# Order of the attention-times-V matmuls among the TensorE work of a slot

A Trainium2 kernel in raw Bass, reviewed for correctness before it was run.

## The reference

~~~python
import numpy as np
import jax
import jax.numpy as jnp
def _softmax(x, axis=-1):
    return jax.nn.softmax(x, axis=axis)
def _gelu(x):
    return jax.nn.gelu(x, approximate=True)
def _silu(x):
    return jax.nn.silu(x)
def _sigmoid(x):
    return jax.nn.sigmoid(x)
def _layernorm(x, axis=-1, eps=1e-05):
    m = jnp.mean(x, axis=axis, keepdims=True)
    v = jnp.var(x, axis=axis, keepdims=True)
    return (x - m) / jnp.sqrt(v + eps)
def _scatter_add(tgt, idx, src, axis=0):
    return tgt.at[idx].add(src)
def _segment_sum(src, seg, n):
    return jax.ops.segment_sum(src, seg, n)
kernel_name = 'mk_flamingo_gated_d1_seqx_r4_c88f54'
def setup_inputs(seed: int=0):
    np.random.seed(seed)
    _w = jnp.asarray
    def _rec_inputs():
        import jax
        import jax.numpy as jnp
        _rk = jax.random.key(seed)
        x = -0.0005207 + 1.001 * jax.random.normal(jax.random.fold_in(_rk, 1), (32, 112, 256), jnp.float32)
        _lenS = 112 - jax.random.randint(jax.random.fold_in(_rk, 7), (32,), 0, max(1, 112 // 4) + 1, jnp.int32)
        _lenS2 = 375 - jax.random.randint(jax.random.fold_in(_rk, 8), (32,), 0, max(1, 375 // 4) + 1, jnp.int32)
        _ctx_1024P = jax.random.normal(jax.random.fold_in(_rk, 11), (32, 16, 256), jnp.float32)
        _ctx_1024c = jax.random.dirichlet(jax.random.fold_in(_rk, 511), 0.3 * jnp.ones((16,), jnp.float32), (32, 375))
        _ctx_1024t = jnp.einsum('bsk,bkd->bsd', _ctx_1024c, _ctx_1024P)
        _ctx_1024t = _ctx_1024t * jax.lax.rsqrt(jnp.mean(jnp.square(_ctx_1024t)) + 1e-12) * 0.953939
        ctx_1024 = -0.000514642 + 1.00011 * (_ctx_1024t + 0.3 * jax.random.normal(jax.random.fold_in(_rk, 611), (32, 375, 256), jnp.float32))
        _g = jax.random.normal(jax.random.fold_in(_rk, 9001), (2, 1), jnp.float32)
        _g = jnp.sign(_g) * jnp.maximum(jnp.abs(_g), 1.0) + (_g == 0) * 1.0
        g_xattn = _g[0]
        g_ffn = _g[1]
        return (x, ctx_1024, g_xattn, g_ffn)
    x, ctx_1024, g_xattn, g_ffn = _rec_inputs()
    def _L0_xattn_setup():
        import jax, jax.numpy as jnp
        import numpy as np
        import math
        B, S, D, H = (1, 512, 256, 16)
        DK = D // H
        DH = 64
        LOG_T_MIN = math.log(0.1)
        LOG_T_MAX = math.log(10.0)
        def _linear(x, W, b):
            return x @ W.T + b
        key = jax.random.key(seed)
        ks = jax.random.split(key, 20)
        p = 0.02
        return {'query': jax.random.normal(ks[0], (B, S, D), jnp.float32), 'key': jax.random.normal(ks[1], (B, S, D), jnp.float32), 'value': jax.random.normal(ks[2], (B, S, D), jnp.float32), 'Wq': jax.random.normal(ks[3], (D, D), jnp.float32) * p, 'bq': jax.random.normal(ks[4], (D,), jnp.float32) * p, 'Wk': jax.random.normal(ks[5], (D, D), jnp.float32) * p, 'bk': jax.random.normal(ks[6], (D,), jnp.float32) * p, 'Wv': jax.random.normal(ks[7], (D, D), jnp.float32) * p, 'bv': jax.random.normal(ks[8], (D,), jnp.float32) * p, 'Wo': jax.random.normal(ks[9], (D, D), jnp.float32) * p, 'bo': jax.random.normal(ks[10], (D,), jnp.float32) * p, 'w1': jax.random.normal(ks[11], (DH, 3), jnp.float32) * 0.3, 'b1': jax.random.normal(ks[12], (DH,), jnp.float32) * 0.1, 'w2': jax.random.normal(ks[13], (DH, DH), jnp.float32) * 0.1, 'b2': jax.random.normal(ks[14], (DH,), jnp.float32) * 0.1, 'w3': jax.random.normal(ks[15], (1, DH), jnp.float32) * 0.1, 'b3': jnp.full((1,), (LOG_T_MIN + LOG_T_MAX) / 2, jnp.float32)}
    _L0_xattn_all = _L0_xattn_setup()
    _L0_xattn_in = {k: v for k, v in _L0_xattn_all.items() if k in ('Wq', 'bq', 'Wk', 'bk', 'Wv', 'bv', 'Wo', 'bo', 'w1', 'b1', 'w2', 'b2', 'w3', 'b3')}
    del _L0_xattn_all
    def _L0_ffn_setup():
        import jax, jax.numpy as jnp
        import numpy as np
        HIDDEN = 256
        INNER = 1024
        def _weight_quant(w):
            scale = 1.0 / jnp.clip(jnp.mean(jnp.abs(w)), 1e-05)
            wq = jnp.clip(jnp.round(w * scale), -1.0, 1.0) / scale
            return w + jax.lax.stop_gradient(wq - w)
        def _act_quant(x):
            scale = 127.0 / jnp.clip(jnp.max(jnp.abs(x), axis=-1, keepdims=True), 1e-05)
            xq = jnp.clip(jnp.round(x * scale), -128.0, 127.0) / scale
            return x + jax.lax.stop_gradient(xq - x)
        def _bitlinear(x, w):
            return jnp.einsum('bsi,oi->bso', _act_quant(x), _weight_quant(w))
        key = jax.random.key(seed)
        k0, k1, k2, k3 = jax.random.split(key, 4)
        x = jax.random.normal(k0, (4, 512, HIDDEN), dtype=jnp.float32)
        w_gate = jax.random.normal(k1, (INNER, HIDDEN), dtype=jnp.float32) / np.sqrt(HIDDEN)
        w_up = jax.random.normal(k2, (INNER, HIDDEN), dtype=jnp.float32) / np.sqrt(HIDDEN)
        w_down = jax.random.normal(k3, (HIDDEN, INNER), dtype=jnp.float32) / np.sqrt(INNER)
        return {'x': x, 'w_gate': w_gate, 'w_up': w_up, 'w_down': w_down}
    _L0_ffn_all = _L0_ffn_setup()
    _L0_ffn_in = {k: v for k, v in _L0_ffn_all.items() if k in ('w_gate', 'w_up', 'w_down')}
    del _L0_ffn_all
    return {'x': x, 'ctx_1024': ctx_1024, 'g_xattn': g_xattn, 'g_ffn': g_ffn, 'L0_xattn_Wq': _L0_xattn_in['Wq'], 'L0_xattn_bq': _L0_xattn_in['bq'], 'L0_xattn_Wk': _L0_xattn_in['Wk'], 'L0_xattn_bk': _L0_xattn_in['bk'], 'L0_xattn_Wv': _L0_xattn_in['Wv'], 'L0_xattn_bv': _L0_xattn_in['bv'], 'L0_xattn_Wo': _L0_xattn_in['Wo'], 'L0_xattn_bo': _L0_xattn_in['bo'], 'L0_xattn_w1': _L0_xattn_in['w1'], 'L0_xattn_b1': _L0_xattn_in['b1'], 'L0_xattn_w2': _L0_xattn_in['w2'], 'L0_xattn_b2': _L0_xattn_in['b2'], 'L0_xattn_w3': _L0_xattn_in['w3'], 'L0_xattn_b3': _L0_xattn_in['b3'], 'L0_ffn_w_gate': _L0_ffn_in['w_gate'], 'L0_ffn_w_up': _L0_ffn_in['w_up'], 'L0_ffn_w_down': _L0_ffn_in['w_down']}
def reference(x, ctx_1024, g_xattn, g_ffn, L0_xattn_Wq, L0_xattn_bq, L0_xattn_Wk, L0_xattn_bk, L0_xattn_Wv, L0_xattn_bv, L0_xattn_Wo, L0_xattn_bo, L0_xattn_w1, L0_xattn_b1, L0_xattn_w2, L0_xattn_b2, L0_xattn_w3, L0_xattn_b3, L0_ffn_w_gate, L0_ffn_w_up, L0_ffn_w_down):
    import jax
    import jax.numpy as jnp
    def _L0_xattn_ref(query, key, value, Wq, bq, Wk, bk, Wv, bv, Wo, bo, w1, b1, w2, b2, w3, b3):
        import jax, jax.numpy as jnp
        import numpy as np
        import math
        B, S, D, H = (1, 512, 256, 16)
        DK = D // H
        DH = 64
        LOG_T_MIN = math.log(0.1)
        LOG_T_MAX = math.log(10.0)
        def _linear(x, W, b):
            return x @ W.T + b
        b, sq, d = query.shape
        sk = key.shape[1]
        h, dk = (H, DK)
        Q = _linear(query, Wq, bq).reshape(b, sq, h, dk).transpose(0, 2, 1, 3)
        K = _linear(key, Wk, bk).reshape(b, sk, h, dk).transpose(0, 2, 1, 3)
        V = _linear(value, Wv, bv).reshape(b, sk, h, dk).transpose(0, 2, 1, 3)
        qk = jnp.einsum('bhqd,bhkd->bhqk', Q, K)
        scores = qk / math.sqrt(dk)
        mean_sim = scores.mean(axis=(-2, -1))
        max_sim = scores.max(axis=-1).mean(axis=-1)
        probs = jax.nn.softmax(scores, axis=-1)
        entropy_proxy = jnp.var(probs, axis=-1, ddof=1).mean(axis=-1)
        feats = jnp.stack([mean_sim, max_sim, entropy_proxy], axis=-1)
        hidden = jax.nn.gelu(_linear(feats, w1, b1), approximate=False)
        hidden = jax.nn.gelu(_linear(hidden, w2, b2), approximate=False)
        log_t = jnp.clip(_linear(hidden, w3, b3), LOG_T_MIN, LOG_T_MAX)
        t = jnp.exp(log_t)[..., None]
        attn_scores = qk / (2.0 * t)
        attn = jax.nn.softmax(attn_scores, axis=-1)
        attn = jnp.nan_to_num(attn, nan=0.0)
        out = jnp.einsum('bhqk,bhkd->bhqd', attn, V)
        out = out.transpose(0, 2, 1, 3).reshape(b, sq, d)
        return _linear(out, Wo, bo)
    def _L0_ffn_ref(x, w_gate, w_up, w_down):
        import jax, jax.numpy as jnp
        import numpy as np
        HIDDEN = 256
        INNER = 1024
        def _weight_quant(w):
            scale = 1.0 / jnp.clip(jnp.mean(jnp.abs(w)), 1e-05)
            wq = jnp.clip(jnp.round(w * scale), -1.0, 1.0) / scale
            return w + jax.lax.stop_gradient(wq - w)
        def _act_quant(x):
            scale = 127.0 / jnp.clip(jnp.max(jnp.abs(x), axis=-1, keepdims=True), 1e-05)
            xq = jnp.clip(jnp.round(x * scale), -128.0, 127.0) / scale
            return x + jax.lax.stop_gradient(xq - x)
        def _bitlinear(x, w):
            return jnp.einsum('bsi,oi->bso', _act_quant(x), _weight_quant(w))
        gate = jax.nn.silu(_bitlinear(x, w_gate))
        up = _bitlinear(x, w_up)
        return _bitlinear(gate * up, w_down)
    x = x + jnp.tanh(g_xattn[0]) * _L0_xattn_ref(_layernorm(x, axis=-1), ctx_1024, ctx_1024, L0_xattn_Wq, L0_xattn_bq, L0_xattn_Wk, L0_xattn_bk, L0_xattn_Wv, L0_xattn_bv, L0_xattn_Wo, L0_xattn_bo, L0_xattn_w1, L0_xattn_b1, L0_xattn_w2, L0_xattn_b2, L0_xattn_w3, L0_xattn_b3)
    x = x + jnp.tanh(g_ffn[0]) * _L0_ffn_ref(_layernorm(x, axis=-1), L0_ffn_w_gate, L0_ffn_w_up, L0_ffn_w_down)
    return x
_drawn_inputs = setup_inputs
def setup_inputs(seed=0):
    import zlib
    import numpy as np
    out = dict(_drawn_inputs(seed))
    spreads = {}
    factors = {'L0_xattn_Wq': 8.0,
     'L0_xattn_bq': 8.0,
     'L0_xattn_Wk': 8.0,
     'L0_xattn_bk': 8.0,
     'L0_xattn_bv': 8.0,
     'L0_xattn_bo': 3.462,
     'L0_xattn_w1': 8.0,
     'L0_xattn_b1': 8.0,
     'L0_xattn_w2': 8.0,
     'L0_xattn_b2': 8.0,
     'L0_xattn_w3': 8.0}
    for name, (base, spread) in spreads.items():
        noise = np.random.default_rng([zlib.crc32(name.encode()), seed]).standard_normal(out[name].shape)
        drawn = base * np.exp(spread * noise) if base else spread * noise
        out[name] = jnp.asarray(drawn.astype(out[name].dtype))
    for name, factor in factors.items():
        out[name] = (out[name] * factor).astype(out[name].dtype)
    return out
~~~

## The kernel before

This version passed the check below.

Parts that the change does not touch are left out, as marked.

~~~python
import math
from contextlib import ExitStack
import concourse.bass as bass
from concourse import mybir
F32 = mybir.dt.float32
BF16 = mybir.dt.bfloat16
ALU = mybir.AluOpType
ACT = mybir.ActivationFunctionType
AX = mybir.AxisListType
B, SQ, SK, D = 32, 112, 375, 256
H, DK = 16, 16
P = 128
C = D // P
HG = P // DK
KC = 3
KR = P
KEYS = [min(KR, SK - c * KR) for c in range(KC)]
SKP = KC * KR
VW = 32
F = 1024
FC = F // P
DH = 64
LOG_T_MIN, LOG_T_MAX = math.log(0.1), math.log(10.0)
EPS = 1e-5
ROUND = 1.5 * 2.0 ** 23
FLT_MAX = 3.4028234663852886e38
TWO_ONES = 1.0 + 0x3F80 / 2.0 ** 23
PARTS = 3
K_STACK = [0, 1, 2, 0, 1, 0]
STACK = len(K_STACK) * DK
MROW = STACK
SLOTS = 8
RING = 4
KRING = 6
CRING = 6
VRING = 3
SRING = 8
K_AHEAD = 2
Q_AHEAD = 2
V_LAG = 2
BACK = 26
O_LAG = 4
P_LAG = 5
LN_GROUPS = [(0, 1), (1, 4), (4, 10)]
HOMED = 4
LN2 = math.log(2.0)
TILES = B * SQ // P
GROUP = 2
EARLY_TILES = 22
EARLY_GROUPS = EARLY_TILES // GROUP
HRING, XRING, T_LAG, Y_LAG, YRING = 4, 8, 2, 5, 4
ON_DVE = 6
XSC_MIN = 1e-5 * math.sqrt(EPS)
GROUPS = TILES // GROUP
TAIL = SLOTS * B + 2
def gated_block(nc, x_d, ctx_d, cst, out_d):
    qbounce = nc.dram_tensor("qbounce", (KRING, PARTS, DK * H, SQ), BF16).ap()
    x2_d = nc.dram_tensor("x2_dram", (B, SQ, D), F32).ap()
# ... lines 59 to 61 left out
    with es:
        def sb(name, shape, dt=F32):
            return es.enter_context(nc.sbuf_tensor(name, shape, dt))
        def ps(name, shape, dt=F32):
            return es.enter_context(nc.psum_tensor(name, shape, dt))
        def sem(name):
            return es.enter_context(nc.semaphore(name))
# ... lines 69 to 105 left out
        LN_REST = LN_GROUPS[-1][1]
        PAIRS = (B - LN_REST) // 2
# ... lines 108 to 111 left out
        FW = D * F // P
# ... lines 113 to 151 left out
        RIDE, RIDE_H, RIDE_G = SK, H // 4 * SQ, H // 4 * SQ + 2 * H
# ... lines 153 to 158 left out
        OT_AT, XT_AT = 2, 0
        V_AT = {6: (0, V_LAG), 7: (1, V_LAG), 0: (2, V_LAG + 1)}
        V_COPY_AT = {7: (0, V_LAG), 0: (1, V_LAG + 1), 1: (2, V_LAG + 1)}
# ... lines 162 to 212 left out
        WEIGHTS = 11
        PRP_ONES, PRP_ROWS, PRP_LN2, PRP_VA = 1, 3, 4, 4 + VRING
        WQ, IDB, TGBO, W1B = 2, 3, 4, 7
        WRAW_AT, ABS_AT, TOT_AT, VA_AT = (6, 0, 3), (13, 7, 10), 14, 19
        SCALE_AT, LEVELS_AT, SCALED = (18, 15, 16), (21, 16, 18), (3, 1, 2)
        PAIR_AT, PAIR_BN, PAIR_AGGR, ROWS_AT = 2, 8, 9, 9
        TN_TOT, TN_SCALE, TN_TGD = 2, 3, 4
        LN_DONE = 4 * len(LN_GROUPS)
        LN_VPE, LN_ALL = LN_DONE + 1, LN_DONE + 2
        LN_AT, LN_SQRT_AT, LN_RSTD_AT = (None, -16, -6), (None, -13, -4), (None, None, -4)
        FIRST_STACK, X2_AT = -10, -8
        REST_VAR, REST_SQRT, REST_RSTD = PAIR_AT + 3 * PAIRS + 5, PAIR_AT + 3 * PAIRS + 6, PAIR_AT + 3 * PAIRS + 8
# ... lines 225 to 233 left out
        ORDER = ["V2", "Q", "K0", "OP", "K1", "OB", "V0", "V1"]
        OF = {"Q": Q_AHEAD, "V0": -V_LAG, "V1": -V_LAG, "V2": -V_LAG - 1, "OP": -P_LAG, "K0": K_AHEAD, "K1": K_AHEAD, "OB": -O_LAG}
        FIRST, FIRST_KEYS = 2, {-16: (0, 0), -14: (0, 1), -12: (1, 0), -10: (1, 1)}
# ... lines 237 to 259 left out
        BETWEEN = {SLOTS * (B + 3) + 4: 0, SLOTS * (B + 3) + 6: 1, SLOTS * (B + 3) + 7: 2, SLOTS * (B + 4) + 1: 3, SLOTS * (B + 4) + 3: 4, SLOTS * (B + 4) + 5: 5, SLOTS * (B + 5) + 6: 6}
        X_AT, SQ_AT = TAIL, 7
        VAR_AT, SQRT_AT, RSTD_AT, RSTD_LATE = SLOTS * B + 6, SLOTS * B + 7, SLOTS * (B + 3) + 2, 18
        LATE_AT = {8: EARLY_GROUPS, 11: EARLY_GROUPS + 1, 14: EARLY_GROUPS + 2}
# ... lines 264 to 912 left out
                if t == REST_SQRT:
                    act.wait_ge(s_ln, LN_VPE)
                    root(LN_REST, B)
                if t == SQRT_AT:
                    act.wait_ge(s_ln2, 1)
                    nc.scalar.activation(sdev2[:, 0:EARLY_TILES], vpe2[:, 0:EARLY_TILES], ACT.Sqrt).then_inc(s_sq2, 1)
                if p == 0 and pair_of(n - 1):
                    act.wait_ge(s_h3, (n - 1) // 2)
                    if n > 3:
                        act.wait_ge(s_ltx, (n - 1) // 2 - 1)
                    nc.scalar.activation(lt[:, :], t_h3, ACT.Identity, bias=b3[:, 0:1]).then_inc(s_lt, 1)
                if p == 2 and pair_of(n - 1):
                    if n == 3:
                        act.wait_ge(s_prp, PRP_LN2)
                    act.wait_ge(s_ltx, (n - 1) // 2)
                    r0 = (n - 3) % RING
                    nc.scalar.activation(ct[:, r0:r0 + 2].rearrange("p b h -> p (b h)"), ltc[:, :], ACT.Exp, scale=-1.0, bias=ln2[:, 0:1]).then_inc(s_c, 1)
                if p == 2 and 0 <= n - 1 < B:
                    b = n - 1
                    act.wait_ge(s_mt, count(1, b, 1))
                    if b > 0:
                        act.wait_ge(s_mrow, count(16, b))
                    nc.scalar.copy(nmt[:, :], t_m).then_inc(s_mtc, 1)
                if p == 4 and 0 <= m < B:
                    act.wait_ge(s_pv, count(4, m, 4))
                    if m > 0:
                        act.wait_ge(s_ob, count(1, m))
                    nc.scalar.copy(oa[:, :, :], o_acc).then_inc(s_oc, 1)
                r = t - BACK - 1
                if 0 <= r < SLOTS * B:
                    nr, pr = divmod(r, SLOTS)
                    if r % 2 == 0 and r >= 4:
                        act.wait_ge(s_pv, count(4, nr, pr // 2 - 1))
                    for i in range(2):
                        h = 2 * pr + i
                        act.wait_ge(s_st, count(2 * SLOTS, nr, h + 1))
                        if h == 0 and nr % 2 == 0:
                            act.wait_ge(s_c, nr // 2 + 1)
                        if r == 0 and i == 0:
                            act.wait_ge(s_fw, 3)
                        nc.scalar.activation(pt[:, (2 * r + i) % 8], st_home(r, i)[:, 0:KC * SQ].rearrange("k (c q) -> k c q", c=KC), ACT.Exp,
                                             scale=ct[:, nr % RING, h:h + 1]).then_inc(s_e2, 1)
                if 0 <= t - 1 < SLOTS * B:
                    ne, pe_ = divmod(t - 1, SLOTS)
                    act.wait_ge(s_max, count(SLOTS, ne, pe_ + 1))
                    if t - 1 >= 2:
                        act.wait_ge(s_bn, count(SLOTS, ne, pe_ - 1))
                    for i in range(2):
                        h = 2 * pe_ + i
                        last = nc.scalar.activation(ex[0:SQ, 2 * ((t - 1) % 2) + i, :], p_s[(t - 1) % 2][0:SQ, i, 0:SK], ACT.Exp,
                                                    bias=nm[:, ne % RING, h:h + 1])
                    last.then_inc(s_e1, 1)
                if copying and 0 < t < BACK:
                    copy_k()
                for i in range(3):
                    if t == ABS_AT[i]:
                        act.wait_ge(s_wl[i], 16)
                        nc.scalar.activation(wq8[i][:, :], wraw[i], ACT.Abs, accum_out=wsum[:, i:i + 1]).then_inc(s_abs, 1)
                    if t == SCALE_AT[i]:
                        act.wait_ge(s_tn, TN_SCALE)
                        nc.scalar.activation(wraw[i], wraw[i], ACT.Copy, scale=wscale[:, i:i + 1], bias=ROUND).then_inc(s_scl, 1)
                if p == 6 and pair_of(n):
                    act.wait_ge(s_h1, n // 2)
                    if n == 2:
                        act.wait_ge(s_w, 16 * WEIGHTS)
                    if n > 2:
                        act.wait_ge(s_h2, n // 2 - 1)
                    nc.scalar.activation(hid1[:, :], t_h1, ACT.Gelu, bias=b1[:, 0:1]).then_inc(s_g1, 1)
                i = group_at(t, 1)
                if i is not None:
                    round_group(i)
            def round_group(i):
                act.wait_ge(s_gx, count(4, i, 4))
                for g in range(GROUP):
                    k = GROUP * i + g
                    last = nc.scalar.activation(fxn[:, i % 2, g], fxn[:, i % 2, g], ACT.Copy, scale=xinv[:, k:k + 1], bias=ROUND)
                last.then_inc(s_gr, 1)
            def tile(s):
                n = s - Y_LAG - 1
                if 0 <= n < TILES - ON_DVE:
                    act.wait_ge(s_y, count(1, n, 1))
                    act.wait_ge(s_ysc, count(1, n, 1))
                    if n >= 2:
                        act.wait_ge(s_yo, count(1, n - 2, 1))
                    nc.scalar.activation(ty[n % 2], p_y[n % 2][:, 0:D], ACT.Copy, scale=ysc[:, n:n + 1]).then_inc(s_yc, 1)
                n = s
                if 0 <= n < TILES:
                    act.wait_ge(s_g, count(1, n, 1))
                    act.wait_ge(s_gs, 4 if n >= EARLY_TILES else 2)
                    if n >= 2:
                        act.wait_ge(s_h, count(1, n - 2, 1))
                    nc.scalar.activation(sg[n % 2].rearrange("p (b k) -> p b k", b=2), p_g[:, :, :], ACT.Silu, scale=gsc[:, n:n + 1]).then_inc(s_sg, 1)
                n = s - 1
                if 0 <= n < TILES:
                    act.wait_ge(s_hinv, count(1, n, 1))
                    if n >= HRING:
                        act.wait_ge(s_hq, count(1, n - HRING, 1))
                    for half in halves(n):
                        nc.scalar.activation(hr[n % HRING][:, half], hh[n % 2][:, half], ACT.Copy, scale=hinv[:, n:n + 1], bias=ROUND).then_inc(s_hr, 1)
                    if n == 0:
                        act.wait_ge(s_tn, TN_TGD)
                    nc.scalar.activation(ysc[:, n:n + 1], hsc[:, n:n + 1], ACT.Copy, scale=tgd[:, 0:1]).then_inc(s_ysc, 1)
                if s - 1 in LATE_AT:
                    round_group(LATE_AT[s - 1])
                if s == SQ_AT:
                    act.wait_ge(s_ln2, 4)
                    nc.scalar.activation(sdev2[:, EARLY_TILES:TILES], vpe2[:, EARLY_TILES:TILES], ACT.Sqrt).then_inc(s_sq2, 1)
            timeline(slot, tile)
        @block.tensor
        def _(pe):
            pe.wait_ge(s_prp, PRP_ONES)
            for _ in range(12):
                nc.tensor.matmul(p_t[0][:, 0:P], ones, ones, start=True, stop=True)
            def take(piece, n):
                free = before(piece, n)
                if free is not None:
                    pe.wait_ge(*free)
            def first_key(f, c):
                if f == 0 and c == 0:
                    pe.wait_ge(s_wk, 16)
                if c == 0:
                    pe.wait_ge(s_ctx[f], 16)
                if f > 0:
                    pe.wait_ge(s_kc, count(2, f - 1, c + 1))
                for k in range(C):
                    last = nc.tensor.matmul(p_t[c][:, 0:SK], wk[:, k, c * P:(c + 1) * P], ctxt[:, f, k, :], start=(k == 0), stop=(k == C - 1))
                last.then_inc(s_kmm, 1)
            def slot(t):
                n, p = divmod(t, SLOTS)
                m, m5, f = n - O_LAG, n - P_LAG, n + K_AHEAD
                mm = nc.tensor.matmul
                if t >= 2:
                    pe.wait_ge(s_e1, min(t - 1, SLOTS * B))
                if p == OT_AT and 0 <= m5 < B:
                    pe.wait_ge(s_ong, count(1, m5, 1))
                    if m5 == B - 1:
                        pe.wait_ge(s_e2, 2 * SLOTS * B)
                    for c in range(C):
                        last = nc.tensor.transpose(ride_of(t, m5)[:, c, :], ong[:, c * P:(c + 1) * P], ident[0:SQ, 0:SQ])
                    last.then_inc(s_ott, 1)
                if p == XT_AT and 0 <= n + Q_AHEAD < B:
                    x = n + Q_AHEAD
                    if x == 0:
                        pe.wait_ge(s_k, 16)
                    else:
                        pe.wait_ge(s_xtc, count(1, x))
                    pe.wait_ge(s_xn, count(1, x, 1))
                    for c in range(C):
                        last = nc.tensor.transpose(ride[t % 2][:, c, :], xn[:, c * P:(c + 1) * P], ident[0:SQ, 0:SQ])
                    last.then_inc(s_xt, 1)
                    if t in FIRST_KEYS:
                        first_key(*FIRST_KEYS[t])
                if 0 <= t < SLOTS * B:
                    if p == 0:
                        pe.wait_ge(s_kst[n % KRING], ring_count(192, n, KRING))
                        pe.wait_ge(s_qst[n % KRING], ring_count(48, n, KRING))
                    for i in range(2):
                        h = 2 * p + i
                        last = mm(p_s[t % 2][0:SQ, i, 0:SK], qst[n % KRING][0:STACK, h, :], kst[n % KRING][0:STACK, h, 0:SK], start=True, stop=True)
                    last.then_inc(s_s, 1)
                r = t - BACK
                g = r - 2
                def pv():
                    ng, pg = divmod(g, SLOTS)
                    grp = pg // 2
                    pe.wait_ge(s_e2, count(2 * SLOTS, ng, 4 * grp + 4))
                    if grp == 0:
                        pe.wait_ge(s_vc, count(3, ng, 3))
                        if ng > 0:
                            pe.wait_ge(s_oc, count(1, ng))
                    for c in range(KC):
                        for i in range(4):
                            last = mm(o_acc[VW * i:VW * (i + 1), grp, :], va[ng % VRING][0:KEYS[c], c, 4 * grp + i, :], pt[0:KEYS[c], (2 * (g - 1) + i) % 8, c, :],
                                      start=(c == 0), stop=(c == KC - 1))
                    last.then_inc(s_pv, 1)
                def scores_t():
                    nr, pr = divmod(r, SLOTS)
                    if pr == 0:
                        pe.wait_ge(s_mrow, count(16, nr, 16))
                        if nr == 0:
                            pe.wait_ge(s_prp, PRP_ROWS)
                            pe.wait_ge(s_ones, 16 * (KRING - 1))
                            pe.wait_ge(s_tn, 1)
                    for i in range(2):
                        h = 2 * pr + i
                        same = r - 1 if t <= TAIL else r - 2
                        if t == TAIL + 1:
                            pe.wait_ge(s_e1, SLOTS * B)
                        elif r > 0:
                            pe.wait_ge(s_e2, 2 * same + i + 1)
                        for c in range(KC):
                            last = mm(st_home(r, i)[:, c * SQ:(c + 1) * SQ], kst[nr % KRING][:, h, c * KR:(c + 1) * KR], qst[nr % KRING][:, h, :], start=True, stop=True)
                        last.then_inc(s_st, 1)
                weighted = 0 <= g < SLOTS * B and g % 2 == 1
                if 0 <= r < SLOTS * B and t >= TAIL:
                    scores_t()
                if p == 1 and pair_of(n - 1):
                    pe.wait_ge(s_lt, (n - 1) // 2)
                if p == 3 and 0 <= n - 1 < B:
                    pe.wait_ge(s_mtc, count(1, n - 1, 1))
                if weighted and p != 7:
                    pv()
                if p == 1 and 0 <= n - 1 < B:
                    if n == 1:
                        pe.wait_ge(s_pre, IDB)
                    if 0 <= n - O_LAG - 1:
                        pe.wait_ge(s_oc, min(n - O_LAG, B))
                    pe.wait_ge(s_mp, count(1, n - 1, 1))
                    nc.tensor.transpose(t_m, nmp[:, :, :].rearrange("q r h -> q (r h)"), identb[0:SQ, 0:SQ]).then_inc(s_mt, 1)
                if p == 5 and pair_of(n):
                    j = n // 2
                    if j == 1:
                        pe.wait_ge(s_pre, W1B)
                    if 0 <= m:
                        pe.wait_ge(s_oc, min(count(1, m, 1), B))
                    pe.wait_ge(s_mtc, count(1, n - 1, 1))
                    pe.wait_ge(s_feat, 2 * j)
                    pe.wait_ge(s_fx, 9 * j)
                    r0 = (n - 2) % RING
                    mm(t_h1, w1b[:, 0], prodm[:, :, :, :].rearrange("p b h c -> p (b h c)"), start=True, stop=False)
                    mm(t_h1, w1b[0:SQ, 1], nm[:, r0:r0 + 2].rearrange("q b h -> q (b h)"), start=False, stop=False)
                    mm(t_h1, w1b[0:SQ, 2], fd[:, :], start=False, stop=True).then_inc(s_h1, 1)
                if p == 7 and pair_of(n):
                    pe.wait_ge(s_g1, n // 2)
                    mm(t_h2, w2t[:, :], hid1[:, :], start=True, stop=True).then_inc(s_h2, 1)
                if p == 1 and active("Q", n):
                    take("Q", n)
                    if n + Q_AHEAD == 0:
                        pe.wait_ge(s_pre, WQ)
                    pe.wait_ge(s_xtc, count(1, n + Q_AHEAD, 1))
                    for c in range(C):
                        for k in range(C):
                            last = mm(p_m[:, c * SQ:(c + 1) * SQ], wq[:, k, c * P:(c + 1) * P], xnt[:, k, :], start=(k == 0), stop=(k == C - 1))
                    last.then_inc(s_qmm, 1)
                if p in V_AT and active(f"V{V_AT[p][0]}", n):
                    ch, lag = V_AT[p]
                    v = n - lag
                    take(f"V{ch}", n)
                    if v == 0 and ch == 0:
                        pe.wait_ge(s_w, 16 * WEIGHTS)
                    for k in range(C):
                        last = mm(p_m[0:KEYS[ch], 0:D], ctxt[:, v % CRING, k, ch * KR:ch * KR + KEYS[ch]], wv[:, k, :], start=(k == 0), stop=(k == C - 1))
                    last.then_inc(s_vmm, 1)
                if p == 3 and active("OP", n):
                    take("OP", n)
                    pe.wait_ge(s_otc, count(1, m5, 1))
                    for k in range(C):
                        last = mm(p_m[0:SQ, 0:D], ot[:, k, :], wo[:, k, :], start=(k == 0), stop=(k == C - 1))
                    last.then_inc(s_op, 1)
                if t in FIRST_KEYS and p != XT_AT:
                    first_key(*FIRST_KEYS[t])
                if p in (2, 4) and f >= FIRST and active("K0", n):
                    c = (p - 2) // 2
                    take(f"K{c}", n)
                    if c == 0:
                        pe.wait_ge(s_ctx[f % CRING], ring_count(16, f, CRING))
                    for k in range(C):
                        last = mm(p_m[:, 0:SK], wk[:, k, c * P:(c + 1) * P], ctxt[:, f % CRING, k, :], start=(k == 0), stop=(k == C - 1))
                    last.then_inc(s_kmm, 1)
                if p == 5 and active("OB", n):
                    take("OB", n)
                    pe.wait_ge(s_oc, count(1, m, 1))
                    for g4 in range(H // 4):
                        last = nc.tensor.transpose(p_m[0:SQ, g4 * P:(g4 + 1) * P], oa[:, g4, :], ident[:, :])
                    last.then_inc(s_ob, 1)
                if weighted and p == 7:
                    if pair_of(n):
                        pe.wait_ge(s_g2, n // 2)
                    pv()
                if 0 <= r < SLOTS * B and t < TAIL:
                    scores_t()
                if p == 7 and pair_of(n):
                    pe.wait_ge(s_g2, n // 2)
                    mm(t_h3, w3b[:, :], hid2[:, :], start=True, stop=True).then_inc(s_h3, 1)
                if t == TOT_AT:
                    pe.wait_ge(s_abs, 3)
                    pe.wait_ge(s_prp, PRP_ONES)
                    mm(p_t[0][:, 0:3], ones, wsum[:, :], start=True, stop=True).then_inc(s_tot, 1)
                i = group_at(t, 3)
                if i is not None:
                    if i == 0:
                        pe.wait_ge(s_e1, SLOTS * B)
                    transpose_group(i)
            def transpose_group(i):
                pe.wait_ge(s_gq, count(1, i, 1))
                if i > 0:
                    pe.wait_ge(s_gc, count(1, i))
                for g in range(GROUP):
                    for c in range(C):
                        last = nc.tensor.transpose(p_xq(i)[:, g, c, :], fxq[:, i % 2, g, c * P:(c + 1) * P], identb[:, :])
                last.then_inc(s_gt, 1)
            def product(dst, wm, n):
                for hf in range(2):
                    for k in range(C):
                        last = nc.tensor.matmul(dst[:, hf, :], xqt(n)[:, k, :], wq8[wm][:, k * F + hf * 512:k * F + (hf + 1) * 512],
                                                start=(k == 0), stop=(k == C - 1))
                return last
            def tile(s):
                n = s
                if 0 <= n < TILES:
                    pe.wait_ge(s_gc, count(1, n // GROUP, 1))
                    if n == 0:
                        pe.wait_ge(s_gc, EARLY_GROUPS)
                        pe.wait_ge(s_otc, B - 1)
                        pe.wait_ge(s_fw, 3)
                    else:
                        pe.wait_ge(s_sg, count(1, n))
                    product(p_g, 0, n).then_inc(s_g, 1)
                n = s
                if 0 <= n < TILES:
                    if n == 0:
                        pe.wait_ge(s_e2, 2 * SLOTS * B)
                    else:
                        pe.wait_ge(s_h, count(1, n))
                    product(p_u, 1, n).then_inc(s_u, 1)
                n = s - Y_LAG
                if 0 <= n < TILES:
                    pe.wait_ge(s_ht[n % HRING], ring_count(16, n, HRING))
                    if n == 0:
                        pe.wait_ge(s_oc, B)
                    elif n == 1:
                        pe.wait_ge(s_x2, B)
                    else:
                        pe.wait_ge(s_yo if n - 2 >= TILES - ON_DVE else s_yc, count(1, n - 2, 1))
                    for k in range(FC):
                        last = nc.tensor.matmul(p_y[n % 2][:, 0:D], hqt[n % HRING][:, k * P:(k + 1) * P], wq8[2][:, k * D:(k + 1) * D], start=(k == 0), stop=(k == FC - 1))
                    last.then_inc(s_y, 1)
                if s - 3 in LATE_AT:
                    if LATE_AT[s - 3] == EARLY_GROUPS:
                        pe.wait_ge(s_otc, B)
                    transpose_group(LATE_AT[s - 3])
            timeline(slot, tile)
def kernel(x, ctx_1024, g_xattn, g_ffn, L0_xattn_Wq, L0_xattn_bq, L0_xattn_Wk, L0_xattn_bk, L0_xattn_Wv, L0_xattn_bv,
           L0_xattn_Wo, L0_xattn_bo, L0_xattn_w1, L0_xattn_b1, L0_xattn_w2, L0_xattn_b2, L0_xattn_w3, L0_xattn_b3,
           L0_ffn_w_gate, L0_ffn_w_up, L0_ffn_w_down):
    import numpy as np
    import concourse.bacc as bacc
    from concourse.bass_utils import run_bass_kernel_spmd as run
    def rows(a, n=P):
        a = np.asarray(a).reshape(-1)
        return np.broadcast_to(a, (n, a.size))
    def by_tile(w):
        w = np.asarray(w)
        return w.reshape(HG, C, DK, -1).transpose(1, 2, 0, 3).reshape(D, -1)
    arrays = {
        "x": x, "ctxt": np.asarray(ctx_1024).transpose(0, 2, 1),
        "wqt": by_tile(L0_xattn_Wq).T, "wkt": by_tile(L0_xattn_Wk).T,
        "bq": by_tile(L0_xattn_bq).reshape(C, P).T, "bk": by_tile(L0_xattn_bk).reshape(C, P).T,
        "wvt": np.asarray(L0_xattn_Wv).T, "wot": np.asarray(L0_xattn_Wo).T,
        "bv": rows(L0_xattn_bv), "bo": rows(L0_xattn_bo),
        "w1b": np.broadcast_to(np.asarray(L0_xattn_w1).T, (P, 3, DH)), "b1": np.asarray(L0_xattn_b1).reshape(DH, 1),
        "w2t": np.asarray(L0_xattn_w2).T, "b2": np.asarray(L0_xattn_b2).reshape(DH, 1),
        "w3b": np.broadcast_to(np.asarray(L0_xattn_w3).reshape(DH, 1), (DH, P)), "b3": rows(L0_xattn_b3),
        "gx": rows(g_xattn), "gf": rows(g_ffn),
        "wgt": np.asarray(L0_ffn_w_gate).T, "wut": np.asarray(L0_ffn_w_up).T, "wdt": np.asarray(L0_ffn_w_down).T,
        "ident": np.eye(P, dtype=np.float32), "hmask": np.tile(np.eye(HG, dtype=np.float32), (DK, 1)),
    }
    arrays = {f"{k}_dram": np.ascontiguousarray(a) for k, a in arrays.items()}
    nc = bacc.Bacc("TRN2", target_bir_lowering=False, num_devices=1)
    aps = {k[:-5]: nc.dram_tensor(k, a.shape, mybir.dt.from_np(a.dtype), kind="ExternalInput").ap() for k, a in arrays.items()}
    out = nc.dram_tensor("out_dram", (B, SQ, D), F32, kind="ExternalOutput").ap()
    gated_block(nc, aps.pop("x"), aps.pop("ctxt"), aps, out)
    return run(nc, [arrays], core_ids=[0]).results[0]["out_dram"]
~~~

## The change

TensorE's slot program interleaves scores, transposed scores, projections and the four P·V groups of each batch. The change defers the group that falls in position 1 of a slot row. It is now issued after the row-max transpose into `t_m` and after the Q projection, instead of ahead of them. The transpose and the projection then reach their consumers on the other engines sooner, and P·V, which nobody needs until later, fills the time afterwards.

~~~diff
--- before.py
+++ after.py
@@ -1109,9 +1109,9 @@
                 if p == 1 and pair_of(n - 1):
                     pe.wait_ge(s_lt, (n - 1) // 2)
                 if p == 3 and 0 <= n - 1 < B:
                     pe.wait_ge(s_mtc, count(1, n - 1, 1))
-                if weighted and p != 7:
+                if weighted and p in (3, 5):
                     pv()
                 if p == 1 and 0 <= n - 1 < B:
                     if n == 1:
                         pe.wait_ge(s_pre, IDB)
@@ -1143,8 +1143,10 @@
                     for c in range(C):
                         for k in range(C):
                             last = mm(p_m[:, c * SQ:(c + 1) * SQ], wq[:, k, c * P:(c + 1) * P], xnt[:, k, :], start=(k == 0), stop=(k == C - 1))
                     last.then_inc(s_qmm, 1)
+                if weighted and p == 1:
+                    pv()
                 if p in V_AT and active(f"V{V_AT[p][0]}", n):
                     ch, lag = V_AT[p]
                     v = n - lag
                     take(f"V{ch}", n)
~~~

## The check

The check is the build for the chip, then a run in the instruction-level simulator with its race detector on. The run must end, and the outputs must be finite and agree with the reference within bounds. The ways it can end:

A. it passes
B. a data race: two accesses to the same memory (SBUF, PSUM or DRAM) that nothing orders, a PSUM bank conflict among them
C. a semaphore race: a wait that different increments can meet, or an increment or clear that is not ordered with a wait and can change what the wait sees
D. deadlock or hang: instructions wait on each other for ever, whether the build finds the cycle, the simulator stops, or the run times out
E. NaN or inf turns up in an output or on the way
F. wrong values: finite, but they differ from the reference by more than the check allows
G. a read of memory that was never written or still holds another tile's data, or an access out of bounds
H. the build refuses the kernel: no space, an operand or instruction that the hardware rules do not allow, or a check of the builder such as low-precision accumulation
I. the chip stops the program with an error

## The review, before the run

**What moves.** `weighted` needs `g = t - 28` odd, so P·V runs at p = 1, 3, 5 and 7. At p = 1, `g = 8(n-4)+5`, which is group 2 of batch n-4. Its old place was before the `t_m` transpose. Its new place is after `last.then_inc(s_qmm, 1)`. Positions 3, 5 and 7 keep their places.

**Bank of `o_acc` (least trust).** `o_acc` holds 4 × 112 = 448 fp32 columns. `RIDE_H = H // 4 * SQ` is also 448, so the small outputs appear to ride in the last 64 columns of that bank. `t_m` is 48 partitions × 112 bf16, or 56 words, and fits there.

The definition is left out, but the waits agree with this reading:
- The transpose waits `s_oc`, ScalarE's read of `o_acc`.
- P·V at p = 3 is preceded by `pe.wait_ge(s_mtc, count(1, n - 1, 1))`.
- P·V at p = 7 is preceded by `s_g2`, and at p = 1 by `s_lt`.

The waits ahead of P·V keep it off the bank while ScalarE reads a rider.

In the old order, p = 1 ran P·V, then the transpose. ScalarE copied `t_m` at p = 2, and the next P·V at p = 3 waited `s_mtc`. In the new order the transpose increments `s_mt`, Q runs, and P·V writes `o_acc` with no wait on `s_mtc`. That wait still stands two positions later.

The ScalarE side is `act.wait_ge(s_mt, count(1, b, 1))`, a wait on the previous `s_mrow`, then `nc.scalar.copy(nmt[:, :], t_m)`. None of these waits covers P·V group 2.

Other possible orderings, at n = 4 (t = 33):
- P·V waits `s_e2 >= 12`, which ScalarE supplies in slot 32, before its copy in slot 34. This does not put the copy first.
- In slot 33 ScalarE has r = 6 and waits `s_pv >= 2`, which is groups 0 and 1 only.
- The first visible ScalarE wait that covers group 2 is r = 7 in slot 34, `s_st >= 15`, which `scores_t` raises behind P·V in slot 33; it too comes after the copy.
- A ScalarE wait on `s_qmm`, if the hidden code has one, would still come before P·V.

So TensorE writes and a ScalarE read of one bank are unordered. `t_m` lies in quadrants 0 and 1, and P·V writes all four through `VW * i`. The bytes differ, but the Trainium skill's PSUM page states that a TensorE write and a ScalarE read in the same bank and quadrant collide even at disjoint columns. Both pieces run at p = 1 for n = 4 to 32, so there are 29 chances.

**Accumulation bits: safe.** Each P·V group issues its three `c` steps inside one `pv()` call. The transpose falls between whole groups, and clearing bits leaves finished data intact.

**`pt` reuse: safe.** ScalarE overwrites the ring only after `s_pv` `count(4, nr, pr // 2 - 1)`. The increments keep their order and number, four per batch.

**Deadlock: none found.** Q's waits are `take("Q", n)` and `s_xtc`. They need copies from slots up to 8n+1, and ScalarE first waits for TensorE work behind group 2 in slot 8n+2. The hidden VectorE program is a small remaining risk.

**`p_m`: safe.** P·V does not touch it, and the piece order is unchanged.

**Tail: safe.** At n = 33 there is no `t_m` transpose (`n - 1 < B` fails), and `scores_t` already runs first there.

**Shapes, operands, numerics: unchanged.** The same matmuls read the same tiles, and nothing new is read unwritten.

Chances: A 8%, B 84%, C 2%, D 3%, E 0.5%, F 1.5%, G 0.5%, H 0.3%, I 0.2%.
Forecast: B

## The result

The version failed with a data race.

~~~text
PsumBankConflict: PSUM bank conflict (core 0): PE WRITE(p_o) and the earlier Activation READ(p_o) both use PSUM bank 6, partitions 0-31, and nothing orders them: the earlier instruction is Activation instruction #134 and engine PE is only synchronized with Activation instructions through #129. Two engines may not access one 2048-byte PSUM bank within the same 32-partition quadrant at the same time, reads included and whether or not their bytes overlap (here partitions 0-47 on Activation and 0-31 on PE): the bank is one single-ported RAM per partition and the hardware does not arbitrate. On trn2 the NEFF runs to completion and NRT reports TRAINIUM_NC_ERROR_TYPE_PSUM_COLLISION (NRT_EXEC_COMPLETED_WITH_ERR, code 1004), a colliding read can return corrupted data and a colliding Activation or DVE write is mostly dropped; measured for every pairing of a PE write, an Activation read or write and a DVE read or write in one block, clean across quadrants and across banks. Order the two with a semaphore wait, or put them on different banks. (neuron-cc's scheduler fences such pairs, in a pass concourse does not run; Tile serializes the accesses to each PSUM bank.)
Prior Instruction I-6914 : ACT TensorCopy wait:S[s_m_rows]>=48 out=[dt.bfloat16@nmt_set:[[112, 48], [1, 112]]] in=[dt.bfloat16@p_o_set+896:[[1024, 48], [1, 112]]]  update:S[s_m_copied]++1
Current Instruction I-10164 :  PE Matmult wait:S[s_exp2]>=12 out=[dt.float32@p_o_set+224:[[512, 32], [1, 112]]] in=[dt.float32@pt_set:[[2688, 128], [1, 112]], dt.float32@va_set+256:[[4608, 128], [1, 32]]] start_tensor_calc=True stop_tensor_calc=False tile_size=(128, 32) tile_position=(0, 0) 
  Fil
~~~

## The repair

A later version passed the same check. Against the failing version:

~~~diff
--- before.py
+++ after.py
@@ -921,24 +921,18 @@
                     if n > 3:
                         act.wait_ge(s_ltx, (n - 1) // 2 - 1)
                     nc.scalar.activation(lt[:, :], t_h3, ACT.Identity, bias=b3[:, 0:1]).then_inc(s_lt, 1)
                 if p == 2 and pair_of(n - 1):
                     if n == 3:
                         act.wait_ge(s_prp, PRP_LN2)
                     act.wait_ge(s_ltx, (n - 1) // 2)
                     r0 = (n - 3) % RING
                     nc.scalar.activation(ct[:, r0:r0 + 2].rearrange("p b h -> p (b h)"), ltc[:, :], ACT.Exp, scale=-1.0, bias=ln2[:, 0:1]).then_inc(s_c, 1)
-                if p == 2 and 0 <= n - 1 < B:
-                    b = n - 1
-                    act.wait_ge(s_mt, count(1, b, 1))
-                    if b > 0:
-                        act.wait_ge(s_mrow, count(16, b))
-                    nc.scalar.copy(nmt[:, :], t_m).then_inc(s_mtc, 1)
                 if p == 4 and 0 <= m < B:
                     act.wait_ge(s_pv, count(4, m, 4))
                     if m > 0:
                         act.wait_ge(s_ob, count(1, m))
                     nc.scalar.copy(oa[:, :, :], o_acc).then_inc(s_oc, 1)
                 r = t - BACK - 1
                 if 0 <= r < SLOTS * B:
                     nr, pr = divmod(r, SLOTS)
                     if r % 2 == 0 and r >= 4:
@@ -946,18 +940,24 @@
                     for i in range(2):
                         h = 2 * pr + i
                         act.wait_ge(s_st, count(2 * SLOTS, nr, h + 1))
                         if h == 0 and nr % 2 == 0:
                             act.wait_ge(s_c, nr // 2 + 1)
                         if r == 0 and i == 0:
                             act.wait_ge(s_fw, 3)
                         nc.scalar.activation(pt[:, (2 * r + i) % 8], st_home(r, i)[:, 0:KC * SQ].rearrange("k (c q) -> k c q", c=KC), ACT.Exp,
                                              scale=ct[:, nr % RING, h:h + 1]).then_inc(s_e2, 1)
+                if p == 1 and 0 <= n - 1 < B:
+                    b = n - 1
+                    act.wait_ge(s_mt, count(1, b, 1))
+                    if b > 0:
+                        act.wait_ge(s_mrow, count(16, b))
+                    nc.scalar.copy(nmt[:, :], t_m).then_inc(s_mtc, 1)
                 if 0 <= t - 1 < SLOTS * B:
                     ne, pe_ = divmod(t - 1, SLOTS)
                     act.wait_ge(s_max, count(SLOTS, ne, pe_ + 1))
                     if t - 1 >= 2:
                         act.wait_ge(s_bn, count(SLOTS, ne, pe_ - 1))
                     for i in range(2):
                         h = 2 * pe_ + i
                         last = nc.scalar.activation(ex[0:SQ, 2 * ((t - 1) % 2) + i, :], p_s[(t - 1) % 2][0:SQ, i, 0:SK], ACT.Exp,
                                                     bias=nm[:, ne % RING, h:h + 1])
@@ -1100,31 +1100,20 @@
                             pe.wait_ge(s_e1, SLOTS * B)
                         elif r > 0:
                             pe.wait_ge(s_e2, 2 * same + i + 1)
                         for c in range(KC):
                             last = mm(st_home(r, i)[:, c * SQ:(c + 1) * SQ], kst[nr % KRING][:, h, c * KR:(c + 1) * KR], qst[nr % KRING][:, h, :], start=True, stop=True)
                         last.then_inc(s_st, 1)
                 weighted = 0 <= g < SLOTS * B and g % 2 == 1
                 if 0 <= r < SLOTS * B and t >= TAIL:
                     scores_t()
-                if p == 1 and pair_of(n - 1):
-                    pe.wait_ge(s_lt, (n - 1) // 2)
-                if p == 3 and 0 <= n - 1 < B:
-                    pe.wait_ge(s_mtc, count(1, n - 1, 1))
                 if weighted and p in (3, 5):
                     pv()
-                if p == 1 and 0 <= n - 1 < B:
-                    if n == 1:
-                        pe.wait_ge(s_pre, IDB)
-                    if 0 <= n - O_LAG - 1:
-                        pe.wait_ge(s_oc, min(n - O_LAG, B))
-                    pe.wait_ge(s_mp, count(1, n - 1, 1))
-                    nc.tensor.transpose(t_m, nmp[:, :, :].rearrange("q r h -> q (r h)"), identb[0:SQ, 0:SQ]).then_inc(s_mt, 1)
                 if p == 5 and pair_of(n):
                     j = n // 2
                     if j == 1:
                         pe.wait_ge(s_pre, W1B)
                     if 0 <= m:
                         pe.wait_ge(s_oc, min(count(1, m, 1), B))
                     pe.wait_ge(s_mtc, count(1, n - 1, 1))
                     pe.wait_ge(s_feat, 2 * j)
                     pe.wait_ge(s_fx, 9 * j)
@@ -1138,18 +1127,20 @@
                 if p == 1 and active("Q", n):
                     take("Q", n)
                     if n + Q_AHEAD == 0:
                         pe.wait_ge(s_pre, WQ)
                     pe.wait_ge(s_xtc, count(1, n + Q_AHEAD, 1))
                     for c in range(C):
                         for k in range(C):
                             last = mm(p_m[:, c * SQ:(c + 1) * SQ], wq[:, k, c * P:(c + 1) * P], xnt[:, k, :], start=(k == 0), stop=(k == C - 1))
                     last.then_inc(s_qmm, 1)
+                if p == 1 and 0 <= n - 1 < B:
+                    pe.wait_ge(s_mtc, count(1, n - 1, 1))
                 if weighted and p == 1:
                     pv()
                 if p in V_AT and active(f"V{V_AT[p][0]}", n):
                     ch, lag = V_AT[p]
                     v = n - lag
                     take(f"V{ch}", n)
                     if v == 0 and ch == 0:
                         pe.wait_ge(s_w, 16 * WEIGHTS)
                     for k in range(C):
@@ -1180,18 +1171,27 @@
                 if weighted and p == 7:
                     if pair_of(n):
                         pe.wait_ge(s_g2, n // 2)
                     pv()
                 if 0 <= r < SLOTS * B and t < TAIL:
                     scores_t()
                 if p == 7 and pair_of(n):
                     pe.wait_ge(s_g2, n // 2)
                     mm(t_h3, w3b[:, :], hid2[:, :], start=True, stop=True).then_inc(s_h3, 1)
+                if p == 0 and 0 <= n - 1 < B:
+                    if n == 1:
+                        pe.wait_ge(s_pre, IDB)
+                    if 0 <= n - O_LAG - 1:
+                        pe.wait_ge(s_oc, min(n - O_LAG, B))
+                    if pair_of(n - 1):
+                        pe.wait_ge(s_lt, (n - 1) // 2)
+                    pe.wait_ge(s_mp, count(1, n - 1, 1))
+                    nc.tensor.transpose(t_m, nmp[:, :, :].rearrange("q r h -> q (r h)"), identb[0:SQ, 0:SQ]).then_inc(s_mt, 1)
                 if t == TOT_AT:
                     pe.wait_ge(s_abs, 3)
                     pe.wait_ge(s_prp, PRP_ONES)
                     mm(p_t[0][:, 0:3], ones, wsum[:, :], start=True, stop=True).then_inc(s_tot, 1)
                 i = group_at(t, 3)
                 if i is not None:
                     if i == 0:
                         pe.wait_ge(s_e1, SLOTS * B)
                     transpose_group(i)
~~~

## Which parts matter

Each of these was run through the same check:

- only the part of the repair at lines 930 to 935 (from `if p == 2 and 0 <= n - 1 < B:`) of the failing version: deadlocked ("DeadlockException: Deadlock detected! / simulate(): machine quiescent with 11 timeline(s) still parked — deadlock: /   core 0 I-130: parked on SemWait { wait: SyncWait { sync_type: semaphore, id: 166, ant_name: Some("s_m_copied"), wait_mode: sem_ge_imm, wait_value: Some(1), wait_reg: None }, receive_overhead_ns: 0 }")
- only the part of the repair at lines 955 to 955 (from `if 0 <= t - 1 < SLOTS * B:`) of the failing version: failed with a data race ("RaceCondition: Single-core race (core 0) / WRITE(nmt) without proper synchronization with prior op WRITE(nmt) which is Activation instruction #52, but this WRITE is only synchronized with Activation instructions through #51. / Prior Instruction I-6735 : ACT TensorCopy wait:S[s_m_transposed]>=1 out=[dt.bfloat16@nmt_set:[[112, 48], [1, 112]]] in=[dt.bfloat16@p_o_set+896:[[1024, 48], [1, 112]]]  update:S[s_m_copied]++1")
- only the part of the repair at lines 1109 to 1121 (from `if p == 1 and pair_of(n - 1):`) of the failing version: deadlocked ("DeadlockException: Deadlock detected! / simulate(): machine quiescent with 42 timeline(s) still parked — deadlock: /   core 0 I-130: parked on SemWait { wait: SyncWait { sync_type: semaphore, id: 166, ant_name: Some("s_m_copied"), wait_mode: sem_ge_imm, wait_value: Some(1), wait_reg: None }, receive_overhead_ns: 0 }")
- only the part of the repair at lines 1147 to 1147 (from `if weighted and p == 1:`) of the failing version: passed the check
- only the part of the repair at lines 1189 to 1189 (from `if t == TOT_AT:`) of the failing version: failed with a data race, as before

## Why

**The fault.** The transpose into `t_m` and the P·V output `o_acc` share PSUM bank 6. The message gives both as `p_o_set`: the ScalarE copy reads at bf16 offset 896, which is fp32 column 448, and the matmul writes at fp32 offset 224, which is group 2 (2 × 112).

In the passing version, P·V at p = 1 ran before the transpose. ScalarE's copy waits `s_mt`, which the transpose raises, so that P·V was finished before the copy began. The next P·V, at p = 3, stood behind `pe.wait_ge(s_mtc, count(1, n - 1, 1))`. The copy was fenced on both sides.

The change put P·V at p = 1 after the transpose, with only the Q projection between them. The `s_mtc` wait stayed at p = 3. Once `s_mt` rises, the copy and the moved P·V may both run.

**The trip in the message.**
- The matmul waits `S[s_exp2]>=12`, so ng = 0, group 2, g = 5 and t = 33 (n = 4, p = 1).
- The copy waits `S[s_m_rows]>=48`, which is 16 × 3, so b = 3, n = 4, p = 2 and slot 34.
- In slot 33 TensorE waits `s_e1` for 32, which the last `ex` activation of ScalarE's slot 32 supplies. The `s_e2` wait for 12 is met earlier in that same slot.
- After that, the visible ScalarE code issues two `pt` and two `ex` activations in slot 33, then the copy. That makes the copy the fifth instruction, which fits #134 against #129.
- The last `s_mtc` value TensorE had waited for was 3, at n = 3. Batch 3's copy raises it to 4.

**The cure.** The part at line 1147 alone passed. It adds this ahead of the moved P·V:

`if p == 1 and 0 <= n - 1 < B:`
`pe.wait_ge(s_mtc, count(1, n - 1, 1))`

It is a real order, because the copy itself raises `s_mtc`. It makes no visible cycle. In ScalarE's slot 34 the copy stands before the `pt` activations that need TensorE's later `scores_t` of slot 33.

**The rest of the repair.** The other lines are not needed to pass the check. Together they move the transpose to the end of p = 0 and the copy to p = 1, and carry the `s_lt` wait along. That should shorten TensorE's wait at p = 1, but no timing was run. The old `s_mtc` wait at p = 3 becomes redundant, because p = 1 waits for the same value.

None of these parts passed by itself; combinations of them were not run:
- Deleting the p = 2 copy alone leaves no visible increment of `s_mtc`, so a wait for 1 is never met.
- Deleting the block at 1109 to 1121 alone removes the only visible increment of `s_mt`. ScalarE's copy for b = 0 then waits on it for ever, and `s_mtc` stays at 0.
- Adding the second copy alone writes `nmt` twice per batch, which gives the reported WRITE against WRITE race.
- Adding the second transpose alone still leaves the p = 1 P·V with no wait on the copy. It failed with a data race as before.

**Not settled.** The deadlock messages do not name the engine of I-130. Only one conflicting pair is printed, so the later trips are inferred from the code. Whether the two instructions overlap in actual time is not shown.

## On a chip

It could do harm: the Trainium skill's PSUM page reports that a TensorE write and a ScalarE read in one bank and quadrant raise a collision even at disjoint columns, and that colliding reads return wrong data, which here would land in `nmt`. The code leaves the pair unordered, but whether they meet in the same cycles on a given run is not shown.

## The review in hindsight

The review chose B and named the right pair, bank and trip. The deciding step was "P·V writes `o_acc` with no wait on `s_mtc`. That wait still stands two positions later." It inferred from `RIDE_H` and the existing waits that `t_m` rides in the last columns of the bank, and the message's offset 896 in bf16 confirms this. Its example, n = 4 and t = 33, is the trip that the checker reported.

There is one small gap. Under "Other possible orderings" it tested `s_e2 >= 12` but not the wait at the head of the slot, `pe.wait_ge(s_e1, min(t - 1, SLOTS * B))`. That one reaches further into ScalarE's slot 32 and is the stronger candidate. It still ends before slot 33, so the conclusion holds.

## What to carry to other kernels

When an instruction moves past a producer on its own engine, find the wait that guarded the next writer of that bank and check that it still stands ahead of the moved one. In PSUM, judge this by bank and quadrant and not by bytes: a small tile riding in spare columns ties its reader to every matmul into that bank that writes a quadrant the reader reads. Here a single wait on the reader's completion semaphore, placed before the moved matmuls, was enough to pass.
